# A change to a kernel

A Trainium2 kernel in raw Bass. Each change is traced through the code before it is run; then its result is given, and at the end why.

## The inputs

The reference program's inputs, by name, type and shape:

~~~text
x: float32 [3125, 256]
src: int32 [50000]
dst: int32 [50000]
edge_attr_64: float32 [50000, 64]
L0_gnn_W1: float32 [256, 256]
L0_gnn_b1: float32 [256]
L0_gnn_W2: float32 [256, 256]
L0_gnn_b2: float32 [256]
L0_gnn_W3: float32 [256, 256]
L0_gnn_b3: float32 [256]
L1_gnn_Wv: float32 [256, 256]
L1_gnn_bv: float32 [256]
L1_gnn_wq: float32 [256]
L1_gnn_bq: float32 []
L1_gnn_wk: float32 [256]
L1_gnn_bk: float32 []
L2_gnn_eps: float32 []
L2_gnn_ee_w1: float32 [64, 256]
L2_gnn_ee_b1: float32 [256]
L2_gnn_ee_w2: float32 [256, 256]
L2_gnn_ee_b2: float32 [256]
L2_gnn_w1: float32 [256, 1024]
L2_gnn_b1: float32 [1024]
L2_gnn_g1: float32 [1024]
L2_gnn_be1: float32 [1024]
L2_gnn_w2: float32 [1024, 1024]
L2_gnn_b2: float32 [1024]
L2_gnn_g2: float32 [1024]
L2_gnn_be2: float32 [1024]
L2_gnn_w3: float32 [1024, 256]
L2_gnn_b3: float32 [256]
L2_gnn_bn_g: float32 [256]
L2_gnn_bn_b: float32 [256]
L3_gnn_W1: float32 [256, 256]
L3_gnn_a1_src: float32 [256]
L3_gnn_a1_dst: float32 [256]
L3_gnn_b1: float32 [256]
L3_gnn_W2: float32 [256, 256]
L3_gnn_a2_src: float32 [256]
L3_gnn_a2_dst: float32 [256]
L3_gnn_b2: float32 [256]
~~~

## The kernel

This version passes the check below. Parts that the changes do not touch are left out, as marked.

~~~python
import numpy as np
from contextlib import ExitStack
import concourse.bass as bass
from concourse import mybir
F32 = mybir.dt.float32
F16 = mybir.dt.float16
BF16 = mybir.dt.bfloat16
I32 = mybir.dt.int32
U16 = mybir.dt.uint16
ALU = mybir.AluOpType
ACT = mybir.ActivationFunctionType
AX = mybir.AxisListType
N, D, E, EDIM, HID = 3125, 256, 50000, 64, 1024
P = 125
NB = N // P
NPAIR = E // (2 * P)
PAD = 128
LO = 2048.0
BIG = 1e30
LN_EPS = 1e-5
SLOPE = 0.2
GB = 5
NG = NB // GB
W, SUBS = 42, 3
NS = SUBS * NB
# ... lines 26 to 30 left out
def sb_of(nc, ctx):
    return lambda name, shape, dt: ctx.enter_context(nc.sbuf_tensor(name, shape, dt))
def sem_of(nc, ctx):
    def sem(name):
        TAKEN.append(nc.alloc_semaphore(name))
        return TAKEN[-1]
    return sem
# ... lines 38 to 43 left out
def stage_windows(nc, k, dst, srcT, dstT):
    with ExitStack() as ctx:
        sb, sem = sb_of(nc, ctx), sem_of(nc, ctx)
        H, T = NPAIR // 2, 4
# ... lines 48 to 64 left out
        s_in, s_tab, s_diag, s_row, s_win, s_out, s_ids = (sem(x) for x in (
            "w_in", "w_tables", "w_diag", "w_rows", "w_windows", "w_out", "w_ids"))
        rows = k.ps[0:NS, 0:2, 0:T * H].rearrange("p m (s h) -> p m s h", s=T)
        with nc.Block() as block:
# ... lines 69 to 161 left out
            def _(pe):
                pe.wait_ge(s_diag, 1)
                for m in range(2):
                    for s in range(T):
                        mm = pe.matmul(rows[:, m, s, :], ones[:, :], diag[:, m, s, :], start=(s == 0), stop=True,
                                       skip_group_check=True)
                mm.then_inc(s_row, 1)
def stage_edges(nc, k, eaT, ee_w1, ee_b1, x):
    SCALE = 16.0
    B_HI, B_LO = EDIM, 96
    FROM, MANY = range(2)
    HALF = 12
    with ExitStack() as ctx:
        sb, sem = sb_of(nc, ctx), sem_of(nc, ctx)
# ... lines 176 to 182 left out
        w_hi = sb("w_hi_e", [128, D], F16)
# ... lines 184 to 188 left out
        e_out = sb("e_out", [W, 2, SUBS, D + 1], F32)
        s_w, s_set, s_store, s_mstore, s_deg = (sem(x) for x in ("e_w", "e_set", "e_store", "e_mstore", "e_deg"))
        s_ea, s_fhi, s_fcopy, s_flo, s_mlp, s_r, s_hot, s_marks, s_acc, s_out_a, s_out_v, s_free, s_masks, s_mfree = (
# ... lines 192 to 198 stand in the diff
            return k.ps[0:W, 3 * h + 2, 64:64 + D + 1]
        def next_window(eng, regs, s):
            for n, reg in regs.items():
                eng.reg_load(reg, k.windows[0:1, 2 * s + n:2 * s + n + 1] if isinstance(s, int)
# ... lines 203 to 230 left out
        with nc.Block() as block:
            @block.sync
            def _(sp):
# ... lines 234 to 241 left out
                with sp.Fori(0, NS) as s:
# ... lines 243 to 245 left out
                    with sp.Fori(0, many) as _:
# ... lines 247 to 251 left out
                        sp.dma_start(ea[:, bass.ds(t % 2, 1)].rearrange("p a e -> p (a e)"),
                                     eaT[:, bass.ds(at_tile * P, 2 * P)]).then_inc(s_ea, 16)
                        sp.reg_add(done, done, 1)
                        sp.reg_add(tile, tile, 2)
                t = sp.snap(done)
                sp.wait_ge(s_flo, t + 1)
# ... lines 258 to 267 stand in the diff
                def body(b, side):
                    pool.wait_ge(s_out_a, b * SUBS + (SUBS + 2))
                    pool.wait_ge(s_out_v, b * SUBS + (SUBS + 2))
                    pool.sem_inc(s_seen, 1)
                    pool.dma_start(dram(k.a_dram, b), a_out[:, side].rearrange("p c n -> p (c n)")).then_inc(s_store, 16)
                    rows = dram(k.e_dram, b)
                    pool.dma_start(rows[0:2 * W].rearrange("(s p) d -> p s d", s=2), e_out[:, side, 0:2]).then_inc(s_store, 16)
# ... lines 275 to 280 stand in the diff
                    pool.wait_ge(s_mstore, b * 16 + 16)
                    pool.sem_inc(s_mfree, 1)
                body(0, 0)
# ... lines 284 to 290 stand in the diff
                dve.memset(w_in[EDIM:128, 1, :], 0.0)
                dve.drain().then_inc(s_set, 1)
                dve.memset(zero[:], 0.0)
                dve.memset(r[:, :, D:D + 1], SCALE)
# ... lines 295 to 317 left out
                def low_features():
                    t = dve.snap(done)
                    dve.wait_ge(s_fhi, t + 1)
                    dve.scalar_tensor_tensor(f_hilo[EDIM:128], slot_of(ea[EDIM:128], t), SCALE, f_hilo[EDIM:128], ALU.mult,
                                             ALU.subtract).then_inc(s_flo, 1)
# ... lines 323 to 402 left out
            def _(pe):
# ... lines 404 to 419 left out
                def body(s, h, part, b, side, half):
                    def visit(first):
# ... lines 422 to 434 left out
                        for i in range(2):
# ... lines 436 to 439 left out
                            mm.then_inc(s_used[i], 1)
                        pe.wait_ge(s_hot, t + 1)
                        pe.wait_ge(s_r, t + 1)
                        for i in range(2):
                            mm = pe.matmul(esum(h), dst_hot[:, i, :], r[:, i, :], start=False, stop=False,
                                           skip_group_check=True)
                        mm.then_inc(s_acc, 1)
# ... lines 447 to 457 left out
def at(s, lag, first=0):
    return not isinstance(s, int) or first <= s - lag < NB
def slot(s, lag, i):
    return (i - lag) % GB
BANK3 = (0, 1, 0, 1, 2)
def split(dve, hi, lo, x2048):
    dve.tensor_scalar(hi, x2048, 1.0 / LO, None, ALU.mult)
    dve.drain()
# ... lines 466 to 507 stand in the diff
    return t[:, bass.ds(b, 1), :].rearrange("p a n -> p (a n)")
def col(t, b):
    return t[:, b:b + 1] if isinstance(b, int) else t[:, bass.ds(b, 1)]
class Ring:
    def __init__(self, nc, ctx, name):
        self.tile = sb_of(nc, ctx)(name, [128, GB, N], F16)
        self.loaded = [sem_of(nc, ctx)(f"{name}{i}") for i in range(GB)]
        self.passes = 0
    def load(self, sp, k, i, b):
        src = k.a_dram[b] if isinstance(b, int) else k.a_dram[bass.ds(b, 1)].rearrange("a p n -> (a p) n")
        sp.dma_start(self.tile[:, i, :], src).then_inc(self.loaded[i], 16)
class Own:
    SCALE, TOP = 64.0, 256.0
    def __init__(self, nc, ctx, name, w, bias, rb1=None, eps=None):
        sb, sem = sb_of(nc, ctx), sem_of(nc, ctx)
        self.wt = sb(f"{name}_w", [128, 2, D], F32)
        self.brow = sb(f"{name}_bias", [P, D], F32)
        self.src = [w.rearrange("(h p) n -> p h n", h=2), row_bcast(bias, P, D)]
# ... lines 526 to 533 left out
        self.w_hi = sb(f"{name}_w_hi", [128, 2, D], F16)
        self.w_lo = sb(f"{name}_w_lo", [128, 2, D], F16)
        self.s_split = sem(f"{name}_split")
    def load(self, sp):
        for tile, src in zip(self.into, self.src):
            sp.dma_start(tile[:], src).then_inc(self.s_w, 16)
    def split(self, dve):
        dve.wait_ge(self.s_w, 16 * self.many)
        dve.tensor_scalar(self.w_hi[:], self.wt[:], self.SCALE, None, ALU.mult)
        dve.drain()
        dve.scalar_tensor_tensor(self.w_lo[:], self.wt[:], self.SCALE, self.w_hi[:], ALU.mult, ALU.subtract)
        dve.drain().then_inc(self.s_split, 1)
class Projection:
    def __init__(self, nc, ctx, name, w, bias, wq, wk, bq=None, bk=None):
        self.name, self.w, self.bias, self.wq, self.wk, self.bq, self.bk = name, w, bias, wq, wk, bq, bk
        sb = sb_of(nc, ctx)
# ... lines 550 to 556 left out
        sb = sb_of(nc, ctx)
# ... lines 558 to 560 left out
    def load(self, sp):
        sp.dma_start(self.wt[:, :, 0:D], self.w.rearrange("(h p) n -> p h n", h=2)).then_inc(self.s_w, 16)
        sp.dma_start(self.wqk[:, 0, :], row_bcast(self.wq, 128, D)).then_inc(self.s_w, 16)
        sp.dma_start(self.wqk[:, 1, :], row_bcast(self.wk, 128, D)).then_inc(self.s_w, 16)
        if self.bias is not None:
            sp.dma_start(self.brow[:], row_bcast(self.bias, P, D)).then_inc(self.s_w, 16)
            sp.dma_start(self.bqk[:, 0:1], row_bcast(self.bq, P, 1)).then_inc(self.s_w, 16)
            sp.dma_start(self.bqk[:, 1:2], row_bcast(self.bk, P, 1)).then_inc(self.s_w, 16)
# ... lines 569 to 588 left out
class MlpWeights:
    SCALE = 64.0
    MANY = 2 + HID // 128
    def __init__(self, nc, ctx, w):
        sb, sem = sb_of(nc, ctx), sem_of(nc, ctx)
        self.w1 = w["w1"].rearrange("(c p) n -> p c n", p=128)
        self.w2 = w["w2"].rearrange("(c p) n -> p c n", p=128)
        self.vectors = [w[v].rearrange("(c p) -> p c", p=128) for v in ("g1", "be1", "g2", "be2")]
        self.hi = sb("mw_hi", [128, self.MANY, HID], F16)
        self.lo = sb("mw_lo", [128, self.MANY, HID], F16)
        self.cols = sb("mw_cols", [128, 4, HID // 128], F32)
# ... lines 600 to 615 stand in the diff
        z = sb("z", [P, GB, D], F32)
        zmax = sb("zmax", [P, GB], F32)
        down = sb("down", [P, GB], F32)
        up = sb("up", [P, GB], F32)
        zt_hi = sb("zt_hi", [128, GB, 2, P], F16)
# ... lines 621 to 642 stand in the diff
                    for q in range(2):
                        sp.dma_start(staged[:, q], mw.w1[:, q]).then_inc(mw.s_in[q], 16)
# ... lines 645 to 746 stand in the diff
                    dve.tensor_scalar(zmax[:, i:i + 1], zmax[:, i:i + 1], 1e-30, None, ALU.max)
# ... lines 748 to 831 stand in the diff
        self.qmax = sb_of(nc, ctx)(f"{name}_qmax", [P, GB, P], F32)
        self.s_mask = [sem_of(nc, ctx)(f"{name}_mask{n}") for n in range(NG)]
        self.s_max = sem_of(nc, ctx)(f"{name}_max")
        self.counts = sb_of(nc, ctx)(f"{name}_counts", [128, NG, GB, GB * P], F16)
        self.s_cnt = [sem_of(nc, ctx)(f"{name}_cnt{n}") for n in range(NG)]
def piece(dram, g, n):
    src = dram[g * GB:(g + 1) * GB] if isinstance(g, int) else dram[bass.ds(g * GB, GB)]
    return src.rearrange("b p n -> p b n")[:, :, n * GB * P:(n + 1) * GB * P]
def stage_project(nc, k, name, mx, source, norm, pw):
    with ExitStack() as ctx:
        sb0, sem0 = sb_of(nc, ctx), sem_of(nc, ctx)
        sb = lambda n, s, d: sb0(f"{name}_{n}", s, d)
        sem = lambda n: sem0(f"{name}_{n}")
        wt, base, bias = pw.wt, pw.base, pw.bias
        if bias is not None:
            brow = pw.brow
# ... lines 848 to 851 left out
        s_x, s_tr, s_xt, s_y, s_h, s_var, s_root, s_shift, s_q, s_seen = (sem(x) for x in (
            "x", "tr", "xt", "y", "h", "var", "root", "shift", "q", "seen"))
        ps_t = [k.ps[:, m, 0:2 * P].rearrange("p (h n) -> p h n", h=2) for m in range(3)]
        ps_y = [k.ps[0:P, 3 + m, 0:D + 2] for m in range(3)]
        with nc.Block() as block:
            @block.sync
            def _(sp):
                for n in range(NG):
                    sp.dma_start(mx.masks[:, n], piece(k.m_dram, 0, n)).then_inc(mx.s_mask[n], 16)
                for n in range(NG):
                    sp.dma_start(mx.counts[:, n], piece(k.a_dram, 0, n)).then_inc(mx.s_cnt[n], 16)
                for n in range(NG):
                    sp.wait_ge(mx.s_max, GB * (n + 1) + 1)
                    sp.dma_start(mx.masks[:, n], piece(k.m_dram, 1, n)).then_inc(mx.s_mask[n], 16)
# ... lines 866 to 905 left out
            def _(dve):
# ... lines 907 to 912 left out
                def step(s, i, it=None):
# ... lines 914 to 920 left out
                    if at(s, 2):
                        b = s - 2
                        y = ps_y[BANK3[slot(s, 2, i)]]
                        dve.wait_ge(s_y, s - 1)
                        dve.scalar_tensor_tensor(blk(qk, b), y[:, D:D + 2], 1.0, base[:], ALU.mult,
                                                 ALU.add).then_inc(s_q, 1)
                        if bias is not None:
                            dve.tensor_tensor(blk(k.h, b)[:, 0:D], y[:, 0:D], brow[:], ALU.add).then_inc(s_h, 1)
# ... lines 929 to 950 left out
                for i in range(GB):
                    step(NB + i, i)
                dve.drain()
                for v, out in enumerate((k.q, k.kk)):
# ... lines 955 to 996 stand in the diff
    UNITS = (NB + 1) // 2
    with ExitStack() as ctx:
        sb0, sem0 = sb_of(nc, ctx), sem_of(nc, ctx)
        sb = lambda n, s, d: sb0(f"{name}_{n}", s, d)
        sem = lambda n: sem0(f"{name}_{n}")
        masks, qmax, s_mask, s_max = mx.masks, mx.qmax, mx.s_mask, mx.s_max
        counts, s_cnt = mx.counts, mx.s_cnt
        brow = sb("bias", [P, D], F32)
        top = sb("top", [P, GB], F32)
# ... lines 1006 to 1013 left out
        s_w, s_qmax, s_tr, s_rcol, s_bc, s_r, s_e, s_x, s_p, s_pv, s_out, s_set = (sem(v) for v in (
            "w", "qmax", "tr", "rcol", "bc", "r", "e", "x", "p", "pv", "out", "set"))
        s_relu = sem("relu")
        s_seen = sem("seen")
# ... lines 1018 to 1174 left out
                def turn(g):
                    pe.wait_ge(s_qmax, g + 1)
                    if not isinstance(g, int) or g >= 1:
                        pe.wait_ge(s_r, g)
                    many, one = spread(0)
                    for j in range(GB):
                        tr = pe.transpose(many[:, j, :] if j < 4 else one, qmax[:, j, :], k.ident[0:P, 0:P])
                    tr.then_inc(s_tr, 1)
# ... lines 1183 to 1206 left out
def stage_mlp(nc, k, w, mw):
    KH = HID // 128
    US, WS = 16.0, 64.0
    TOP = 256.0
    with ExitStack() as ctx:
        sb, sem = sb_of(nc, ctx), sem_of(nc, ctx)
# ... lines 1213 to 1218 left out
        rows = sb("m_rows", [P, 2, HID], F32)
# ... lines 1220 to 1230 left out
        mv = sb("m_mv", [P, 3, 2], F32)
# ... lines 1232 to 1234 left out
        s_w, s_in, s_tr0, s_ht = sem("m_w"), sem("m_in"), sem("m_tr0"), sem("m_ht")
        s_mm = [sem("m_mm1"), sem("m_mm2"), sem("m_mm3")]
        s_var = [sem("m_var1"), sem("m_var2"), sem("m_var3")]
        s_root = [sem("m_root1"), sem("m_root2"), sem("m_root3")]
        s_scale = [sem("m_scale1"), sem("m_scale2")]
        s_un = [sem("m_un1"), sem("m_un2")]
        s_tr = [sem("m_tr1"), sem("m_tr2")]
# ... lines 1242 to 1250 left out
        loops = sb("loops", [P, NB, P], F16)
# ... lines 1252 to 1313 left out
                def turn(l, b):
                    pe.wait_ge(s_un[l], b + 1)
                    for c in range(KH):
                        tr = pe.transpose(ps_u[:, c // 4, c % 4, :], un[:, l, c * 128:(c + 1) * 128], k.ident[0:P, 0:P])
                        if c % 4 == 3:
                            tr.then_inc(s_tr[l], 1)
# ... lines 1320 to 1548 left out
        sem = sem_of(nc, ctx)
        s_var, s_root, s_norm, s_store = sem("o_var"), sem("o_root"), sem("o_norm"), sem("o_store")
        rows = out.rearrange("(b p) d -> p b d", p=P)
        with nc.Block() as block:
            @block.scalar
            def _(act):
                act.wait_ge(s_var, 1)
                act.activation(k.rstd[:], k.rstd[:], ACT.Sqrt).then_inc(s_root, 1)
            @block.vector
            def _(dve):
                norm_factors(dve, k, s_var, s_root)
                for n in range(NG):
                    for b in range(n * GB, (n + 1) * GB):
                        norm_block(dve, k, blk(k.xs, b), b)
                    dve.drain().then_inc(s_norm, 1)
            @block.sync
            def _(sp):
                for n in range(NG):
                    sp.wait_ge(s_norm, n + 1)
                    sp.dma_start(rows[:, n * GB:(n + 1) * GB], groups_of(k.xs)[n]).then_inc(s_store, 16)
                sp.wait_ge(s_store, 16 * NG)
def program(nc, ins, outs):
    TAKEN.clear()
    with ExitStack() as ctx:
        sb = sb_of(nc, ctx)
        k = Core()
        k.ps = ctx.enter_context(nc.psum_tensor("ps", [128, 8, 512], F32))
        k.ident = sb("ident", [128, 128], F32)
        k.ident16 = sb("ident16", [P, P], F16)
        k.deg, k.deg1, k.dinv, k.dinv_lo, k.rstd, k.mean, k.q, k.kk, k.q_slope = (sb(v, [P, NB], F32) for v in (
            "deg", "deg1", "dinv", "dinv_lo", "rstd", "mean", "q", "kk", "q_slope"))
        k.xs = sb("xs", [P, NB, D], F32)
        k.stats = sb("stats", [P, NB, 6], F32)
        k.mv = sb("mv", [P, NB, 2], F32)
        k.windows_dram = nc.dram_tensor("windows_dram", (NS, 2), I32).ap()
        k.a_dram = nc.dram_tensor("a_dram", (NB, 128, N), F16).ap()
        k.m_dram = nc.dram_tensor("m_dram", (NB, 128, N), BF16).ap()
        k.e_dram = nc.dram_tensor("e_dram", (NB, P, D + 1), F32).ap()
# ... lines 1587 to 1598 left out
        p3 = Projection(nc, ctx, "p3", ins["L3_gnn_W1"], None, ins["L3_gnn_a1_src"], ins["L3_gnn_a1_dst"])
        p4 = Projection(nc, ctx, "p4", ins["L3_gnn_W2"], None, ins["L3_gnn_a2_src"], ins["L3_gnn_a2_dst"])
        first = ExitStack()
        p1 = Projection(nc, first, "p1", ins["L1_gnn_Wv"], ins["L1_gnn_bv"], ins["L1_gnn_wq"], ins["L1_gnn_wk"],
                        ins["L1_gnn_bq"], ins["L1_gnn_bk"])
        with ExitStack() as gcn:
            sbg = sb_of(nc, gcn)
# ... lines 1606 to 1615 stand in the diff
            mx = Maxima(nc, att, "m1")
            stage_project(nc, k, "p1", mx, k.xs, True, p1)
# ... lines 1618 to 1621 left out
        w = {v: ins["L2_gnn_" + v] for v in (
            "w1", "w2", "w3", "b1", "b2", "b3", "g1", "be1", "g2", "be2", "bn_g", "bn_b")}
        mw = MlpWeights(nc, mid, w)
        with ExitStack() as gin:
# ... lines 1626 to 1633 stand in the diff
        k.h = sb("h_att2", [P, NB, D + 1], F32)
        with ExitStack() as att:
# ... lines 1636 to 1648 left out
def kernel(**inputs):
# ... lines 1650 to 1658 left out
    ins = {n: nc.dram_tensor("in_" + n, v.shape, mybir.dt.from_np(v.dtype), kind="ExternalInput").ap()
# ... lines 1660 to 1664 left out
~~~

## The check

Each version is built for the chip and then run in the instruction-level simulator with its race detector on. The run must end, and the outputs must be finite and agree with the reference within bounds. A version can fail by a data race, a semaphore race, a deadlock, NaN or inf, wrong values, a read of memory that it has not written, or a refusal by the build. The simulator fills memory that was never written with NaN and refuses most reads of bytes that still belong to an earlier tile.

## Change 1, to the kernel above

~~~diff
--- before.py
+++ after.py
@@ -192,7 +192,7 @@
             sem(x) for x in ("e_ea", "e_fhi", "e_fcopy", "e_flo", "e_mlp", "e_r", "e_hot", "e_marks", "e_acc", "e_out_a",
                              "e_out_v", "e_free", "e_masks", "e_mfree"))
         s_used = [sem("e_used0"), sem("e_used1")]
-        s_seen, s_stored = sem("e_seen"), sem("e_stored")
+        s_seen = sem("e_seen")
         s_x = sem("e_x")
         mlp = k.ps[0:P, 6, :].rearrange("p (i f) -> p i f", i=2)
         def esum(h):
@@ -258,10 +258,6 @@
                 sp.wait_ge(s_fcopy, t + 1)
                 sp.wait_ge(s_ea, t * 16 + 16)
                 sp.dma_start(ea[:, bass.ds(t % 2, 1)].rearrange("p a e -> p (a e)"), eaT[:, 0:2 * P]).then_inc(s_ea, 16)
-                sp.wait_ge(s_stored, 1)
-                with nc.allow_non_contiguous_dma(reason="one column"):
-                    sp.dma_start(k.deg[:], k.e_dram[:, :, D].rearrange("b p -> p b")).then_inc(s_deg, 16)
-                sp.wait_ge(s_deg, 16)
             @block.gpsimd
             def _(pool):
                 pool.dma_start(k.xs[:], x.rearrange("(b p) d -> p b d", p=P)).then_inc(s_x, 16)
@@ -275,6 +271,8 @@
                     pool.dma_start(rows[2 * W:P], e_out[0:P - 2 * W, side, 2]).then_inc(s_store, 16)
                     pool.wait_ge(s_store, b * 48 + 48)
                     pool.sem_inc(s_free, 1)
+                    with nc.allow_non_contiguous_dma(reason="one column"):
+                        pool.dma_start(col(k.deg, b), rows[:, D:D + 1]).then_inc(s_deg, 16)
                     pool.wait_ge(s_masks, b + 2)
                     pool.sem_inc(s_seen, 1)
                     pool.dma_start(dram(k.m_dram, b), m_out[:]).then_inc(s_mstore, 16)
@@ -284,7 +282,7 @@
                 with pool.Fori(0, NB // 2) as it:
                     body(it * 2 + 1, 1)
                     body(it * 2 + 2, 0)
-                pool.sem_inc(s_stored, 1)
+                pool.wait_ge(s_deg, 16 * NB)
                 pool.wait_ge(s_x, 16)
             @block.vector
             def _(dve):
@@ -466,42 +464,6 @@
     return dve.scalar_tensor_tensor(lo, hi, -LO, x2048, ALU.mult, ALU.add)
 def groups_of(tile):
     return [tile[:, g * GB:(g + 1) * GB] for g in range(NG)]
-def stage_first_split(nc, k, ring, parts, owns):
-    with ExitStack() as ctx:
-        sb, sem = sb_of(nc, ctx), sem_of(nc, ctx)
-        g = sb("first_g", [P, NB, D], F32)
-        s_deg, s_root, s_g, s_hi = sem("f_deg"), sem("f_root"), sem("f_g"), sem("f_hi")
-        with nc.Block() as block:
-            @block.sync
-            def _(sp):
-                for i in range(GB):
-                    ring.load(sp, k, i, i)
-                for own in owns:
-                    own.load(sp)
-            @block.scalar
-            def _(act):
-                act.wait_ge(s_deg, 1)
-                act.activation(k.dinv[:], k.deg1[:], ACT.Sqrt).then_inc(s_root, 1)
-                for n, (src, out) in enumerate(zip(groups_of(g), groups_of(parts))):
-                    act.wait_ge(s_g, n + 1)
-                    act.mul(out[:, :, 0:D], src, 1.0 / LO).then_inc(s_hi, 1)
-            @block.vector
-            def _(dve):
-                dve.tensor_scalar(k.deg1[:], k.deg[:], 1.0, None, ALU.add).then_inc(s_deg, 1)
-                dve.wait_ge(s_root, 1)
-                dve.reciprocal(k.dinv[:], k.dinv[:])
-                dve.drain()
-                dve.tensor_scalar(k.dinv_lo[:], k.dinv[:], LO, None, ALU.mult)
-                dve.drain()
-                for n in range(NG + 1):
-                    if n < NG:
-                        scale = k.dinv_lo[:, n * GB:(n + 1) * GB].unsqueeze(2).to_broadcast([P, GB, D])
-                        dve.tensor_tensor(groups_of(g)[n], groups_of(k.xs)[n], scale, ALU.mult).then_inc(s_g, 1)
-                    if n >= 1:
-                        dve.wait_ge(s_hi, n)
-                        out = groups_of(parts)[n - 1]
-                        dve.scalar_tensor_tensor(out[:, :, D:2 * D], out[:, :, 0:D], -LO, groups_of(g)[n - 1],
-                                                 ALU.mult, ALU.add)
 def blk(t, b):
     if isinstance(b, int):
         return t[:, b, :]
@@ -600,16 +562,81 @@
         self.ymax = sb("mw_ymax", [P, NB], F32)
         self.s_in = [sem("mw_in0"), sem("mw_in1")]
         self.s_hi, self.s_lo, self.s_cols = sem("mw_hi"), sem("mw_lo"), sem("mw_cols")
-def stage_aggregate(nc, k, name, ring, last_pass, parts, finish, own, out_parts=None, mw=None, then=()):
-    gin = finish == "gin"
+def norm_factors(dve, k, s_var, s_root):
+    for b in range(NB):
+        dve.bn_aggr(k.mv[:, b, :], k.stats[:, b, :])
+    dve.drain()
+    dve.tensor_scalar(k.rstd[:], k.mv[:, :, 1], LN_EPS, None, ALU.add).then_inc(s_var, 1)
+    dve.tensor_copy(k.mean[:], k.mv[:, :, 0])
+    dve.wait_ge(s_root, 1)
+    dve.reciprocal(k.rstd[:], k.rstd[:])
+    dve.drain()
+def norm_block(dve, k, out, b):
+    return dve.tensor_scalar(out, blk(k.xs, b), col(k.mean, b), col(k.rstd, b), ALU.subtract, ALU.mult)
+def bank_of(i):
+    return i
+class Split:
+    def __init__(self, nc, ctx, name, normalise, scratch):
+        sem = sem_of(nc, ctx)
+        self.normalise, self.scratch = normalise, scratch
+        self.s_root, self.s_given, self.s_hi, self.s_g, self.s_lo, self.s_ready = (
+            sem(f"{name}_{v}") for v in ("root", "given", "hi", "g", "lo", "ready"))
+    def act(self, act, k, parts):
+        act.wait_ge(self.s_ready, 1)
+        root = k.rstd if self.normalise else k.dinv
+        act.activation(root[:], root[:] if self.normalise else k.deg1[:], ACT.Sqrt).then_inc(self.s_root, 1)
+        for n, out in enumerate(groups_of(parts)):
+            act.wait_ge(self.s_given, n + 1)
+            if not self.normalise:
+                act.mul(out[:, :, 0:D], self.scratch[n % 2], 1.0 / LO).then_inc(self.s_hi, 1)
+                continue
+            x = groups_of(k.xs)[n]
+            act.copy(out[:, :, 0:D], x).then_inc(self.s_hi, 1)
+            if n >= 2:
+                act.wait_ge(self.s_lo, (n - 1) * GB)
+            act.mul(self.scratch[n % 2], x, LO).then_inc(self.s_g, 1)
+    def dve_first(self, dve, k):
+        if self.normalise:
+            for b in range(NB):
+                dve.bn_aggr(k.mv[:, b, :], k.stats[:, b, :])
+            dve.drain()
+            dve.tensor_scalar(k.rstd[:], k.mv[:, :, 1], LN_EPS, None, ALU.add).then_inc(self.s_ready, 1)
+            dve.tensor_copy(k.mean[:], k.mv[:, :, 0])
+            dve.wait_ge(self.s_root, 1)
+            dve.reciprocal(k.rstd[:], k.rstd[:])
+        else:
+            dve.tensor_scalar(k.deg1[:], k.deg[:], 1.0, None, ALU.add).then_inc(self.s_ready, 1)
+            dve.wait_ge(self.s_root, 1)
+            dve.reciprocal(k.dinv[:], k.dinv[:])
+            dve.drain()
+            dve.tensor_scalar(k.dinv_lo[:], k.dinv[:], LO, None, ALU.mult)
+        dve.drain()
+    def dve_group(self, dve, k, parts, n):
+        if n < NG:
+            if self.normalise:
+                for b in range(n * GB, (n + 1) * GB):
+                    norm_block(dve, k, blk(k.xs, b), b)
+                dve.drain().then_inc(self.s_given, 1)
+            else:
+                scale = k.dinv_lo[:, n * GB:(n + 1) * GB].unsqueeze(2).to_broadcast([P, GB, D])
+                if n >= 2:
+                    dve.wait_ge(self.s_lo, (n - 1) * GB)
+                dve.tensor_tensor(self.scratch[n % 2], groups_of(k.xs)[n], scale, ALU.mult).then_inc(self.s_given, 1)
+        if n >= 1:
+            out = groups_of(parts)[n - 1]
+            dve.wait_ge(self.s_hi, n)
+            if self.normalise:
+                dve.wait_ge(self.s_g, n)
+            dve.scalar_tensor_tensor(out[:, :, D:2 * D], out[:, :, 0:D], -LO, self.scratch[(n - 1) % 2],
+                                     ALU.mult, ALU.add).then_inc(self.s_lo, GB)
+def stage_aggregate(nc, k, name, ring, passes, at_once, ahead, owns, mw=None, then=()):
+    gin = mw is not None
+    TAIL_A, TAIL_B, TAIL_C = 18, 21, 24
     with ExitStack() as ctx:
         sb0, sem0 = sb_of(nc, ctx), sem_of(nc, ctx)
         sb = lambda n, s, d: sb0(f"{name}_{n}", s, d)
         sem = lambda n: sem0(f"{name}_{n}")
         a_ring = ring.tile
-        before = ring.passes * NG * 16
-        ring.passes += 1
-        brow = own.brow
         for projection in then:
             projection.scratch(nc, ctx)
         z_lo = sb("z_lo", [P, 3, D], F32)
@@ -621,22 +648,30 @@
         zt_lo = sb("zt_lo", [128, GB, 2, P], F16)
         t = sb("t", [P, D], F32)
         g = sb("g", [P, D], F32)
-        s_agg, s_loop, s_zlo, s_top, s_zs, s_tr, s_zhi, s_ztlo, s_y, s_post = (sem(x) for x in (
-            "agg", "loop", "zlo", "top", "zs", "tr", "zhi", "ztlo", "y", "post"))
+        (s_agg, s_loop, s_zlo, s_top, s_zs, s_tr, s_zhi, s_ztlo, s_y, s_post, s_parts) = (
+            [sem(f"{x}{n}") for n in range(len(passes))]
+            for x in ("agg", "loop", "zlo", "top", "zs", "tr", "zhi", "ztlo", "y", "post", "parts"))
         ps_t = k.ps[:, 6, 0:2 * P].rearrange("p (h n) -> p h n", h=2)
         ps_y = k.ps[0:P, 7, 0:D]
         if gin:
             e_in = sb("e_in", [P, GB, D], F32)
             er = sb("er", [P, GB, D], F32)
-            rb1row, eps1 = own.rb1row, own.eps1
             s_e = [sem(f"e{i}") for i in range(GB)]
             s_er = sem("er")
             staged = sb("staged", [128, 2, HID], F32)
+            first_scratch = [z[:], er[:]]
+        else:
+            g_in = sb("g_in", [P, 2, GB, D], F32)
+            first_scratch = [g_in[:, 0], g_in[:, 1]]
+        prelude = Split(nc, ctx, f"{name}_split", gin, first_scratch)
+        rows_of = er if gin else z
         with nc.Block() as block:
             @block.sync
             def _(sp):
-                for projection in then:
-                    projection.load(sp)
+                for i in range(GB):
+                    ring.load(sp, k, i, i)
+                for own in owns:
+                    own.load(sp)
                 if gin:
                     for i in range(GB):
                         sp.dma_start(e_in[:, i, :], k.e_dram[i][:, 0:D]).then_inc(s_e[i], 16)
@@ -645,102 +680,137 @@
                     for n, v in enumerate(mw.vectors):
                         with nc.allow_non_contiguous_dma(reason="4 vectors of 1024"):
                             sp.dma_start(mw.cols[:, n, :], v).then_inc(mw.s_cols, 16)
-                with sp.Fori(1, NG) as it:
-                    for i in range(GB):
-                        b = it * GB + i
-                        sp.wait_ge(s_agg, it * GB + (i - GB + 1))
-                        ring.load(sp, k, i, b)
-                        if gin:
-                            sp.wait_ge(s_er, it * GB + (i - GB + 1))
-                            sp.dma_start(e_in[:, i, :], k.e_dram[bass.ds(b, 1), :, 0:D].rearrange("a p n -> (a p) n")).then_inc(s_e[i], 16)
-                        if gin and i >= 3:
-                            q = i - 3
-                            sp.wait_ge(mw.s_lo, it * 2 + (q - 1))
-                            sp.dma_start(staged[:, q], mw.w2[:, bass.ds(it * 2 + (q - 2), 1)].rearrange("p a n -> p (a n)")
-                                         ).then_inc(mw.s_in[q], 16)
+                for n in range(len(passes)):
+                    with sp.Fori(1, NG) as it:
+                        for i in range(GB):
+                            b = it * GB + i
+                            sp.wait_ge(s_agg[n], it * GB + (i - GB + 1))
+                            ring.load(sp, k, i, b)
+                            if gin:
+                                sp.wait_ge(s_er, it * GB + (i - GB + 1))
+                                sp.dma_start(e_in[:, i, :], k.e_dram[bass.ds(b, 1), :, 0:D].rearrange("a p n -> (a p) n")).then_inc(s_e[i], 16)
+                            if gin and i >= 3:
+                                q = i - 3
+                                sp.wait_ge(mw.s_lo, it * 2 + (q - 1))
+                                sp.dma_start(staged[:, q], mw.w2[:, bass.ds(it * 2 + (q - 2), 1)].rearrange("p a n -> p (a n)")
+                                             ).then_inc(mw.s_in[q], 16)
+                    if n < len(passes) - 1:
+                        for i in range(GB):
+                            sp.wait_ge(s_agg[n], NB - GB + i + 1)
+                            ring.load(sp, k, i, i)
                 if gin:
                     sp.wait_ge(mw.s_cols, 64)
-                if not last_pass:
-                    for i in range(GB):
-                        sp.wait_ge(s_agg, NB - GB + i + 1)
-                        ring.load(sp, k, i, i)
+            if then:
+                @block.gpsimd
+                def _(pool):
+                    for projection in then:
+                        projection.load(pool)
             @block.tensor
             def _(pe):
-                pe.wait_ge(own.s_split, 1)
-                def step(s, i, it=None):
-                    if at(s, 0):
-                        pe.wait_ge(s_loop, s + 1)
-                        bank = BANK3[i]
-                        for c in range(NB):
-                            mm = pe.matmul(k.ps[0:P, bank, :], a_ring[0:P, i, c * P:(c + 1) * P], parts[:, c, :],
-                                           start=(c == 0), stop=(c == NB - 1))
-                        mm.then_inc(s_agg, 1)
-                    if at(s, 1):
-                        j = slot(s, 1, i)
-                        src = er if gin else z
-                        pe.wait_ge(s_zs, s)
-                        if not isinstance(s, int) or s >= 2:
-                            pe.wait_ge(s_zhi, s - 1)
-                            pe.wait_ge(s_ztlo, s - 1)
-                        for h in range(2):
-                            tr = pe.transpose(ps_t[:, h, :], src[:, j, h * 128:(h + 1) * 128], k.ident[0:P, 0:P])
-                        tr.then_inc(s_tr, 1)
-                    if at(s, 2):
-                        j = slot(s, 2, i)
-                        pe.wait_ge(s_zhi, s - 1)
-                        pe.wait_ge(s_ztlo, s - 1)
-                        if not isinstance(s, int) or s >= 3:
-                            pe.wait_ge(s_post, s - 2)
-                        for h in range(2):
-                            for part_z, part_w in ((zt_hi, own.w_hi), (zt_hi, own.w_lo), (zt_lo, own.w_hi)):
-                                mm = pe.matmul(ps_y, part_z[:, j, h, :], part_w[:, h, :],
-                                               start=(h == 0 and part_z is zt_hi and part_w is own.w_hi),
-                                               stop=(h == 1 and part_z is zt_lo))
-                        mm.then_inc(s_y, 1)
-                for i in range(GB):
-                    step(i, i)
-                with pe.Fori(1, NG) as it:
-                    for i in range(GB):
-                        step(it * GB + i, i, it)
-                for i in range(2):
-                    step(NB + i, i)
+                def sums(n, s, i, first, end):
+                    parts = passes[n][0]
+                    if first == 0:
+                        pe.wait_ge(s_loop[n], s + 1)
+                    for c in range(first, end):
+                        mm = pe.matmul(k.ps[0:P, bank_of(i), :], a_ring[0:P, i, c * P:(c + 1) * P], parts[:, c, :],
+                                       start=(c == 0), stop=(c == NB - 1), skip_group_check=True)
+                    if end == NB:
+                        mm.then_inc(s_agg[n], 1)
+                def turn(n, s, i):
+                    pe.wait_ge(s_zs[n], s + 1)
+                    if not isinstance(s, int) or s >= 1:
+                        pe.wait_ge(s_zhi[n], s)
+                        pe.wait_ge(s_ztlo[n], s)
+                    for h in range(2):
+                        tr = pe.transpose(ps_t[:, h, :], rows_of[:, i, h * 128:(h + 1) * 128], k.ident[0:P, 0:P])
+                    tr.then_inc(s_tr[n], 1)
+                def weigh(n, s, i):
+                    own = owns[n]
+                    pe.wait_ge(s_zhi[n], s + 1)
+                    pe.wait_ge(s_ztlo[n], s + 1)
+                    if not isinstance(s, int) or s >= 1:
+                        pe.wait_ge(s_post[n], s)
+                    elif n >= 1:
+                        pe.wait_ge(s_post[n - 1], NB)
+                    for h in range(2):
+                        for part_z, part_w in ((zt_hi, own.w_hi), (zt_hi, own.w_lo), (zt_lo, own.w_hi)):
+                            mm = pe.matmul(ps_y, part_z[:, i, h, :], part_w[:, h, :],
+                                           start=(h == 0 and part_z is zt_hi and part_w is own.w_hi),
+                                           stop=(h == 1 and part_z is zt_lo))
+                    mm.then_inc(s_y[n], 1)
+                def opening(n, together):
+                    given = prelude.s_lo if n == 0 else s_parts[n - 1]
+                    def piece_of(first, end):
+                        pe.wait_ge(given, end)
+                        for s in range(together):
+                            sums(n, s, s, first, end)
+                    if n == 0:
+                        for m in range(NG):
+                            piece_of(m * GB, (m + 1) * GB)
+                    else:
+                        piece_of(0, TAIL_A)
+                        turn(n - 1, NB - 1, GB - 1)
+                        weigh(n - 1, NB - 2, GB - 2)
+                        piece_of(TAIL_A, TAIL_B)
+                        weigh(n - 1, NB - 1, GB - 1)
+                        piece_of(TAIL_B, TAIL_C)
+                        piece_of(TAIL_C, NB)
+                for n in range(len(passes)):
+                    together = at_once if n == 0 else ahead
+                    opening(n, together)
+                    pe.wait_ge(owns[n].s_split, 1)
+                    for s in range(together, GB):
+                        sums(n, s, s, 0, NB)
+                        for u in range(1 if s == together else s, s + 1):
+                            turn(n, u - 1, u - 1)
+                            if u >= 2:
+                                weigh(n, u - 2, u - 2)
+                    with pe.Fori(1, NG) as it:
+                        for i in range(GB):
+                            sums(n, it * GB + i, i, 0, NB)
+                            turn(n, it * GB + (i - 1), (i - 1) % GB)
+                            weigh(n, it * GB + (i - 2), (i - 2) % GB)
+                last = len(passes) - 1
+                turn(last, NB - 1, GB - 1)
+                weigh(last, NB - 2, GB - 2)
+                weigh(last, NB - 1, GB - 1)
             @block.scalar
             def _(act):
-                def step(s, i, it=0):
-                    if at(s, 0):
-                        act.wait_ge(s_agg, s + 1)
-                        act.mul(z_lo[:, BANK3[i], :], k.ps[0:P, BANK3[i], D:2 * D], 1.0 / LO).then_inc(s_zlo, 1)
-                    if at(s, 0):
-                        act.wait_ge(s_top, s + 1)
-                        rows = er if gin else z
-                        act.activation(rows[:, i, :], rows[:, i, :], ACT.Copy, scale=up[:, i:i + 1]).then_inc(s_zs, 1)
-                    if at(s, 1):
-                        act.wait_ge(s_tr, s)
-                        if not isinstance(s, int) or s >= GB + 1:
-                            act.wait_ge(s_y, s - GB)
-                        act.copy(zt_hi[:, slot(s, 1, i)], ps_t).then_inc(s_zhi, 1)
-                    if gin and it is not None and i in (1, 3):
-                        q = i // 2
-                        act.wait_ge(mw.s_in[q], it * 16 + 16)
-                        act.mul(blk(mw.hi, it * 2 + q), staged[:, q], mw.SCALE).then_inc(mw.s_hi, 1)
-                for i in range(GB):
-                    step(i, i)
-                with act.Fori(1, NG) as it:
+                prelude.act(act, k, passes[0][0])
+                for n in range(len(passes)):
+                    def step(s, i, it=0):
+                        if at(s, 0):
+                            act.wait_ge(s_agg[n], s + 1)
+                            act.mul(z_lo[:, BANK3[i], :], k.ps[0:P, bank_of(i), D:2 * D], 1.0 / LO).then_inc(s_zlo[n], 1)
+                            act.wait_ge(s_top[n], s + 1)
+                            act.activation(rows_of[:, i, :], rows_of[:, i, :], ACT.Copy, scale=up[:, i:i + 1]).then_inc(s_zs[n], 1)
+                        if at(s, 1):
+                            act.wait_ge(s_tr[n], s)
+                            if not isinstance(s, int) or s >= GB + 1:
+                                act.wait_ge(s_y[n], s - GB)
+                            act.copy(zt_hi[:, slot(s, 1, i)], ps_t).then_inc(s_zhi[n], 1)
+                        if gin and it is not None and i in (1, 3):
+                            q = i // 2
+                            act.wait_ge(mw.s_in[q], it * 16 + 16)
+                            act.mul(blk(mw.hi, it * 2 + q), staged[:, q], mw.SCALE).then_inc(mw.s_hi, 1)
                     for i in range(GB):
-                        step(it * GB + i, i, it)
-                step(NB, 0, None)
+                        step(i, i)
+                    with act.Fori(1, NG) as it:
+                        for i in range(GB):
+                            step(it * GB + i, i, it)
+                    step(NB, 0, None)
             @block.vector
             def _(dve):
-                own.split(dve)
-                if gin:
-                    dve.tensor_scalar(rb1row[:], rb1row[:], 0.0, None, ALU.max)
-                    dve.tensor_scalar(eps1[:], eps1[:], 1.0, None, ALU.add)
-                    dve.drain()
-                def loops(s, i, it):
-                    dve.wait_ge(ring.loaded[i], it * 16 + (before + 16))
+                def loops(n, s):
+                    if s >= NB:
+                        n, s = n + 1, s - NB
+                    if n == len(passes):
+                        return
+                    i = s % GB
+                    dve.wait_ge(ring.loaded[i], (n * NG + s // GB) * 16 + 16)
                     own_block = a_ring[0:P, i, s * P:(s + 1) * P]
-                    dve.tensor_tensor(own_block, own_block, k.ident16[:], ALU.add).then_inc(s_loop, 1)
-                def top(i, rows):
+                    dve.tensor_tensor(own_block, own_block, k.ident16[:], ALU.add).then_inc(s_loop[n], 1)
+                def top(n, i, rows):
                     dve.drain()
                     dve.tensor_reduce(zmax[:, i:i + 1], rows, AX.X, ALU.max, apply_absolute_value=True)
                     dve.drain()
@@ -748,84 +818,84 @@
                     dve.drain()
                     dve.reciprocal(up[:, i:i + 1], zmax[:, i:i + 1])
                     dve.drain()
-                    dve.tensor_scalar(up[:, i:i + 1], up[:, i:i + 1], own.TOP, None, ALU.mult).then_inc(s_top, 1)
-                def step(s, i, it=None):
-                    if at(s, 0):
-                        if s + 1 < NB:
-                            loops(s + 1, (i + 1) % GB, (s + 1) // GB)
+                    dve.tensor_scalar(up[:, i:i + 1], up[:, i:i + 1], Own.TOP, None, ALU.mult).then_inc(s_top[n], 1)
+                def step(n, s, i):
+                    finish, out_parts = passes[n][1:]
+                    own = owns[n]
+                    brow = own.brow
+                    if s < NB:
+                        loops(n, s + 3)
                         if gin:
-                            dve.wait_ge(s_e[i], 16 if it is None else it * 16 + 16)
-                            dve.tensor_tensor(er[:, i, :], e_in[:, i, :], rb1row[:], ALU.add).then_inc(s_er, 1)
-                        dve.wait_ge(s_zlo, s + 1)
-                        dve.tensor_tensor(z[:, i, :], k.ps[0:P, BANK3[i], 0:D], z_lo[:, BANK3[i], :], ALU.add)
-                        top(i, er[:, i, :] if gin else z[:, i, :])
-                    if at(s, 1):
-                        j = slot(s, 1, i)
-                        dve.wait_ge(s_zhi, s)
-                        if not isinstance(s, int) or s >= GB + 1:
-                            dve.wait_ge(s_y, s - GB)
-                        dve.tensor_tensor(zt_lo[:, j], ps_t, zt_hi[:, j], ALU.subtract).then_inc(s_ztlo, 1)
-                    if at(s, 2):
-                        b, j = s - 2, slot(s, 2, i)
+                            dve.wait_ge(s_e[i], (s // GB) * 16 + 16)
+                            dve.tensor_tensor(er[:, i, :], e_in[:, i, :], own.rb1row[:], ALU.add).then_inc(s_er, 1)
+                        dve.wait_ge(s_zlo[n], s + 1)
+                        dve.tensor_tensor(z[:, i, :], k.ps[0:P, bank_of(i), 0:D], z_lo[:, BANK3[i], :], ALU.add)
+                        top(n, i, rows_of[:, i, :])
+                    if 1 <= s <= NB:
+                        j = (i - 1) % GB
+                        dve.wait_ge(s_zhi[n], s)
+                        if s >= GB + 1:
+                            dve.wait_ge(s_y[n], s - GB)
+                        dve.tensor_tensor(zt_lo[:, j], ps_t, zt_hi[:, j], ALU.subtract).then_inc(s_ztlo[n], 1)
+                    if s >= 2:
+                        b, j = s - 2, (i - 2) % GB
                         if gin:
-                            dve.tensor_scalar(down[:, j:j + 1], zmax[:, j:j + 1], 1.0 / (own.SCALE * own.TOP), None, ALU.mult)
-                            dve.scalar_tensor_tensor(t[:], blk(k.xs, b), eps1[:, 0:1], z[:, j, :], ALU.mult, ALU.add)
+                            dve.tensor_scalar(down[:, j:j + 1], zmax[:, j:j + 1], 1.0 / (Own.SCALE * Own.TOP), None, ALU.mult)
+                            dve.scalar_tensor_tensor(t[:], blk(k.xs, b), own.eps1[:, 0:1], z[:, j, :], ALU.mult, ALU.add)
                             dve.drain()
                             dve.scalar_tensor_tensor(g[:], brow[:], col(k.deg1, b), t[:], ALU.mult, ALU.add)
                             dve.drain()
-                            dve.wait_ge(s_y, s - 1)
+                            dve.wait_ge(s_y[n], s - 1)
                             dve.scalar_tensor_tensor(blk(k.y, b), ps_y, down[:, j:j + 1], g[:], ALU.mult,
-                                                     ALU.add).then_inc(s_post, 1)
+                                                     ALU.add).then_inc(s_post[n], 1)
                             dve.drain()
                             dve.tensor_reduce(col(mw.ymax, b), blk(k.y, b), AX.X, ALU.max, apply_absolute_value=True)
                             return
-                        dve.scalar_tensor_tensor(down[:, j:j + 1], zmax[:, j:j + 1], 1.0 / (own.SCALE * own.TOP),
+                        dve.scalar_tensor_tensor(down[:, j:j + 1], zmax[:, j:j + 1], 1.0 / (Own.SCALE * Own.TOP),
                                                  col(k.dinv, b), ALU.mult, ALU.mult)
                         dve.drain()
-                        dve.wait_ge(s_y, s - 1)
+                        dve.wait_ge(s_y[n], s - 1)
                         dve.scalar_tensor_tensor(t[:], ps_y, down[:, j:j + 1], brow[:], ALU.mult,
-                                                 ALU.add).then_inc(s_post, 1)
+                                                 ALU.add).then_inc(s_post[n], 1)
                         dve.drain()
                         if finish == "gcn":
                             dve.tensor_scalar(g[:], t[:], 0.0, col(k.dinv_lo, b), ALU.max, ALU.mult)
                             dve.drain()
                             out = blk(out_parts, b)
                             split(dve, out[:, 0:D], out[:, D:2 * D], g[:])
+                            dve.drain().then_inc(s_parts[n], 1)
                         else:
                             dve.tensor_tensor(blk(k.xs, b), t[:], blk(k.xs, b), ALU.add)
                             dve.drain()
                             dve.bn_stats(blk(k.stats, b), blk(k.xs, b))
-                        dve.drain()
-                def low_weights(i, it=0):
+                            dve.drain()
+                def low_weights(it, i):
                     q = i // 2
                     dve.wait_ge(mw.s_hi, it * 2 + (q + 1))
                     dve.scalar_tensor_tensor(blk(mw.lo, it * 2 + q), staged[:, q], mw.SCALE, blk(mw.hi, it * 2 + q), ALU.mult,
                                              ALU.subtract).then_inc(mw.s_lo, 1)
-                loops(0, 0, 0)
-                for i in range(GB):
-                    step(i, i)
-                    if gin and i in (1, 3):
-                        low_weights(i)
-                for projection in then:
-                    projection.fold(dve)
-                for it in range(1, NG):
-                    for i in range(GB):
-                        step(it * GB + i, i, it)
-                        if gin and i in (1, 3):
-                            low_weights(i, it)
-                for i in range(2):
-                    step(NB + i, i)
-def norm_factors(dve, k, s_var, s_root):
-    for b in range(NB):
-        dve.bn_aggr(k.mv[:, b, :], k.stats[:, b, :])
-    dve.drain()
-    dve.tensor_scalar(k.rstd[:], k.mv[:, :, 1], LN_EPS, None, ALU.add).then_inc(s_var, 1)
-    dve.tensor_copy(k.mean[:], k.mv[:, :, 0])
-    dve.wait_ge(s_root, 1)
-    dve.reciprocal(k.rstd[:], k.rstd[:])
-    dve.drain()
-def norm_block(dve, k, out, b):
-    return dve.tensor_scalar(out, blk(k.xs, b), col(k.mean, b), col(k.rstd, b), ALU.subtract, ALU.mult)
+                prelude.dve_first(dve, k)
+                for m in range(NG + 1):
+                    prelude.dve_group(dve, k, passes[0][0], m)
+                    if m == 1:
+                        loops(0, 0)
+                        loops(0, 1)
+                        loops(0, 2)
+                owns[0].split(dve)
+                if gin:
+                    dve.tensor_scalar(owns[0].rb1row[:], owns[0].rb1row[:], 0.0, None, ALU.max)
+                    dve.tensor_scalar(owns[0].eps1[:], owns[0].eps1[:], 1.0, None, ALU.add)
+                    dve.drain()
+                for n in range(len(passes)):
+                    for s in range(NB + 2):
+                        step(n, s, s % GB)
+                        if gin and s % GB in (1, 3) and s < NB:
+                            low_weights(s // GB, s % GB)
+                        if s == 3 and n + 1 < len(passes):
+                            owns[n + 1].split(dve)
+                        if n == 1 and s == GB - 1:
+                            for projection in then:
+                                projection.fold(dve)
 class Maxima:
     def __init__(self, nc, ctx, name):
         self.masks = sb_of(nc, ctx)(f"{name}_masks", [128, NG, GB, GB * P], BF16)
@@ -955,42 +1025,6 @@
                     dve.tensor_copy(out[:], qk[:, :, v])
                 dve.drain()
                 dve.tensor_scalar(k.q_slope[:], k.q[:], SLOPE, None, ALU.mult)
-def stage_norm_split(nc, k, name, ring, parts, own):
-    with ExitStack() as ctx:
-        sem = lambda n: sem_of(nc, ctx)(f"{name}_{n}")
-        g = sb_of(nc, ctx)(f"{name}_g", [P, 2, GB, D], F32)
-        s_var, s_root, s_x, s_g, s_hi, s_lo = (sem(x) for x in ("var", "root", "x", "g", "hi", "lo"))
-        with nc.Block() as block:
-            @block.sync
-            def _(sp):
-                own.load(sp)
-                for i in range(GB):
-                    ring.load(sp, k, i, i)
-            @block.scalar
-            def _(act):
-                act.wait_ge(s_var, 1)
-                act.activation(k.rstd[:], k.rstd[:], ACT.Sqrt).then_inc(s_root, 1)
-                for n in range(NG):
-                    x, out = groups_of(k.xs)[n], groups_of(parts)[n]
-                    act.wait_ge(s_x, n + 1)
-                    act.copy(out[:, :, 0:D], x).then_inc(s_hi, 1)
-                    if n >= 2:
-                        act.wait_ge(s_lo, n - 1)
-                    act.mul(g[:, n % 2], x, LO).then_inc(s_g, 1)
-            @block.vector
-            def _(dve):
-                norm_factors(dve, k, s_var, s_root)
-                for n in range(NG + 1):
-                    if n < NG:
-                        for b in range(n * GB, (n + 1) * GB):
-                            norm_block(dve, k, blk(k.xs, b), b)
-                        dve.drain().then_inc(s_x, 1)
-                    if n >= 1:
-                        out = groups_of(parts)[n - 1]
-                        dve.wait_ge(s_hi, n)
-                        dve.wait_ge(s_g, n)
-                        dve.scalar_tensor_tensor(out[:, :, D:2 * D], out[:, :, 0:D], -LO, g[:, (n - 1) % 2],
-                                                 ALU.mult, ALU.add).then_inc(s_lo, 1)
 def stage_attention(nc, k, name, mx, finish, bias=None):
     GW = GB * P
     AHEAD, LEAD, E_SLOTS, P_SLOTS = 19, 7, 2, 4
@@ -1606,10 +1640,8 @@
             pa, pb = sbg("parts_a", [P, NB, 2 * D], F16), sbg("parts_b", [P, NB, 2 * D], F16)
             ring = Ring(nc, gcn, "a_ring")
             owns = [Own(nc, gcn, f"g{n}", ins[f"W{n}T"], ins[f"L0_gnn_b{n}"]) for n in (1, 2, 3)]
-            stage_first_split(nc, k, ring, pa, owns)
-            stage_aggregate(nc, k, "g1", ring, False, pa, "gcn", owns[0], out_parts=pb)
-            stage_aggregate(nc, k, "g2", ring, False, pb, "gcn", owns[1], out_parts=pa, then=[p1, p3, p4])
-            stage_aggregate(nc, k, "g3", ring, True, pa, "last", owns[2])
+            stage_aggregate(nc, k, "gcn", ring, [(pa, "gcn", pb), (pb, "gcn", pa), (pa, "last", None)], 3, 2, owns,
+                            then=[p1, p3, p4])
         recycle(nc)
         with ExitStack() as att:
             k.h = sb_of(nc, att)("h_att", [P, NB, D + 1], F32)
@@ -1626,8 +1658,7 @@
             pa = sb_of(nc, gin)("parts_c", [P, NB, 2 * D], F16)
             ring = Ring(nc, gin, "a_ring2")
             own = Own(nc, gin, "gi", ins["L2_gnn_ee_w2"], ins["L2_gnn_ee_b2"], ins["L2_gnn_ee_b1"], ins["L2_gnn_eps"])
-            stage_norm_split(nc, k, "p2", ring, pa, own)
-            stage_aggregate(nc, k, "gi", ring, True, pa, "gin", own, mw=mw)
+            stage_aggregate(nc, k, "gi", ring, [(pa, "gin", None)], 3, 2, [own], mw=mw)
         stage_mlp(nc, k, w, mw)
         mid.close()
         recycle(nc)
~~~

### Trace

1. Inventory in diff order.
   - `s_stored` goes. The sync load of `k.deg` becomes one Pool DMA per block into `col(k.deg, b)`, counted on `s_deg`.
   - `stage_first_split` and `stage_norm_split` go. `norm_factors` and `norm_block` move up. `Split` appears, with six semaphores and two scratch areas.
   - `stage_aggregate` takes all passes: semaphore lists per pass, sums in banks 0-4, `z_lo` still three slots, `g_in` new, `z`/`er` used as scratch for gin.
   - Sync loops over passes and Pool loads `then`. PE gets `sums/turn/weigh/opening`. DVE adds the identity three blocks ahead. The callers change.

2. Degree column. `rows[:, D:D+1]` is read after `pool.wait_ge(s_store, b * 48 + 48)`. Each body adds 16 three times (`a_dram`, rows 0:84, rows 84:125), so b=0 needs 48, b=12 needs 624 and b=24 needs 1200, all of which arrive. All 125 rows of column 256 are then in DRAM. Could several DMAs in flight on `s_deg` fool a wait? The Trainium skill (DMA) warns of this for intermediate counts, but the only wait is `16 * NB` = 400, the full sum of 25 DMAs. The old `s_stored` wait leaves with its increment. Closed.

3. Non-gin prelude. DVE writes `deg1`, increments `s_ready`; ACT takes the root into `dinv`; DVE inverts, drains, writes `dinv_lo`, drains. Group 0 writes `g_in[0]`; call 1 writes `g_in[1]`, waits `s_hi` 1, forms the low part and adds 5 to `s_lo`. Call 2 rewrites `g_in[0]` after `s_lo` >= 5, already met by call 1. ACT's read of `g_in[0]` ended before `s_hi` 1. Call 4 waits 15, met by calls 1 to 3. Call 5 brings 25, PE's last `given`. The same-engine read of scratch is covered, since `s_hi` n implies ACT waited `s_given` n.

4. `.then_inc(self.s_lo, GB)` adds 5 from a DVE instruction. Is that legal? The Trainium skill's overview says compute semaphores increment by 1. Whether the builder refuses 5 is not shown by the printed lines. If accepted, all waits are in multiples of 5 and fit. This stays an open doubt, of unknown builder behaviour.

5. Gin prelude. Scratch is `z` and `er`. ACT writes group 0 to `z`, 1 to `er`, 2 to `z` after `s_lo` >= 5, which DVE call 1 gives after reading `z`. Group 4 needs 15, given by call 3. DVE call 3 needs `s_g` 3, and ACT's group 2 needed only 5: no cycle. Does step 0 overwrite `er` while scratch is live? DVE's last scratch read is call 5, after `s_g` 5; `owns[0].split(dve)` with drains follows before the `er` write. Closed.

6. First pass on PE. `opening(0, 3)` waits `s_lo` 5, 10, 15, 20, 25 and writes banks 0, 1, 2. `sums` with `first == 0` waits `s_loop[0]` 1, 2, 3, given at m == 1, after `s_lo` 5 and on ring loads that sync issues first. Interleaved groups are in different banks, and `start` clears only its own 2 KiB bank (Trainium skill, PSUM). `skip_group_check=True` is set.
   - s=3 waits `s_loop` 4, the first act of DVE step 0. Then u=1,2,3: turn 0; turn 1, weigh 0; turn 2, weigh 1. turn 2 needs `s_zs` 3 and `s_ztlo` 2, both from step 2, which needs `s_zhi` 2 (turn 1 done). weigh 1 needs `s_post` 1, from step 2 with `s_y` 1 (weigh 0 done).
   - s=4: turn 3, weigh 2 with `s_post` 2 from step 3. Loop s=5: turn 4, weigh 3. Each block occurs once.

7. Lookahead of three. DVE step s waits for ring block s+3. Step 2 needs block 5, loaded after `s_agg` 1. Step 12 needs block 15, after `s_agg` 11, given by then. In gin, sync must also pass `s_er` and `mw.s_lo`: block 10 follows the block 9 items, `s_er` 5 and `mw.s_lo` 2; DVE asks for it at step 7, with both given by steps 4 and 3. Block 14 follows `mw.s_lo` 3, given at step 6 and needed at step 11. ACT at s=6 needs `s_in[0]` 32, issued at block 8 after `s_agg` 4, `s_er` 4, `s_lo` 1. No cycle.

8. Bank and slot reuse. `sums` of s overwrites bank s % 5 last used by s-5; `s_loop` s+1 comes from step s-3, after DVE read block s-5 in order and after ACT's `s_zlo`. `z_lo` slot 0 serves i=0 and 2, but ACT waits `s_top` of each block before the next, so DVE has read the former. Closed.

9. Pass change, n=1. Does PE write bank 0 while block 20 is being read? `s_parts[0]` 18 proves only step 19. But `sums` also waits `s_loop[1]` 1, raised by `loops(0, 25)` in step 22, after step 20 read bank 0. Bank 1 waits for step 23, after block 21 was read. The parts count alone would not close it; the loop count does.

10. Deadlock at the change. PE has turned through 23 and weighed through 22. Step 22 needs `s_y` 21, step 23 `s_y` 22, step 24 `s_y` 23: met. The reload of slots needs `s_agg[0]` 21..25: met. turn 24 needs `s_zs` 25 (step 24 top), `s_zhi` 24, `s_ztlo` 24 (turn 23 done). weigh 23 needs `s_post` 23, step 24. Piece 18-21 needs parts 21, step 22. weigh 24 needs `s_zhi` 25 from ACT `step(NB, 0, None)`, `s_ztlo` 25 and `s_post` 24 from step 25. Piece 21-24 needs parts 24, step 25; piece 24-25 needs parts 25, step 26 with `s_y` 25. All follow in order.

11. Parts buffers. Pass 1 writes `pa` from step (1,2); pass 0's reads of `pa` ended at `s_agg[0]` 25, seen through `s_zlo`. Pass 2 reads each `pa` block after its `s_parts[1]`, incremented on a drain after `split`. Weights: `owns[n+1].split` at s=3 precedes PE's `s_split` wait.

12. State carried over. `weigh(1, 0)` waits `s_post[0]` 25, so `ps_y` is free. `turn(1, 0)` waits for nothing on `ps_t`, but weigh 24 already waited `s_zhi` and `s_ztlo` 25. `zt_hi` slot 0 is rewritten after `s_tr[1]` 1, after PE saw parts 25, which needed `s_y[0]` 25. `ring.loaded[i]` targets (n*5 + s//5)*16+16: n=1, s=0 gives 96, the sixth load. n=2, s=24 gives 240, the fifteenth. Correct.

13. `projection.load(pool)` uses plain copies without cast; `fold` runs at n=1, s=4. Its body is left out. Space: `g_in` adds 10240 bytes per partition where `first_g` of 25600 stood in its own stage. Visible residents (`xs` 25600, parts 51200, ring 31250, owns 15360, scratch near 25700) leave tens of KiB under 208 KiB, with the projections' scratch unseen. Gin adds no tile.

14. Weighing. No fault was found. The riskiest access is PE's early write of banks 0 and 1 at a pass change, closed by `pe.wait_ge(s_loop[n], s + 1)`. Residual doubt lies in the increment of 5 and unseen allocations. The forecast is a pass.

Verdict before the run: it passes the check (chance of passing: 84 in 100).

### Result

The version passed the check. It also gave the right result on a Trainium2 chip.

## Why change 1 passed

A near version failed with a data race:

~~~text
RaceCondition: Single-core race (core 0)
WRITE(gcn_g_in) without proper synchronization with prior op READ(gcn_g_in) which is DVE instruction #2015, but this WRITE is only synchronized with DVE instructions through #2013.
Prior Instruction I-6910 : DVE TensorScalarPtr out=[dt.float16@parts_a_set+256:[[12800, 125], [512, 5], [1, 256]]] in=[dt.float16@parts_a_set:[[12800, 125], [512, 5], [1, 256]], -2048, dt.float32@gcn_g_in_set:[[2560, 125], [1, 1280]]] op0=AluOpType.mult reverse0=False op1=AluOpType.add reverse1=False apply_transpose=False is_tensor_scalar_addr=False is_scalar_tensor_tensor=True is_tensor_tensor_scan=False negate_second_output=False  update:S[gcn_split_lo]+=5
[cut]
~~~

From that version to this one:

~~~diff
--- before.py
+++ after.py
@@ -620,4 +620,6 @@
             else:
                 scale = k.dinv_lo[:, n * GB:(n + 1) * GB].unsqueeze(2).to_broadcast([P, GB, D])
+                if n >= 2:
+                    dve.wait_ge(self.s_lo, (n - 1) * GB)
                 dve.tensor_tensor(self.scratch[n % 2], groups_of(k.xs)[n], scale, ALU.mult).then_inc(self.s_given, 1)
         if n >= 1:
~~~

The easiest place to break is the reuse of `g_in`. Before the change, `stage_first_split` kept all 25 blocks in `g`, so no group overwrote another and no wait was needed. Now `first_scratch = [g_in[:, 0], g_in[:, 1]]` holds two groups, and group 2 is written over group 0.

In `dve_group`, call 1 reads `scratch[0]` in the `scalar_tensor_tensor` that ends in `.then_inc(self.s_lo, GB)`. Call 2 then writes `scratch[0]` with `dve.tensor_tensor`. Both are DVE instructions. Between them only `dve.wait_ge(self.s_lo, (n - 1) * GB)`, here 5, proves that the read has finished. For groups 3 and 4 it asks for 10 and 15, which calls 2 and 3 complete.

The near version lacks that wait. Its message names the read as DVE #2015, with output at `parts_a` offset 256, input `gcn_g_in` at offset 0 and `gcn_split_lo` +=5, which is call 1. The write is known only to follow DVE #2013; it is likely call 2's, as the message does not print it.

The deciding rule is the message's: queue order on DVE does not order a write behind an earlier read. The Trainium skill gives a measured case only for read after write. The near version on a chip: not run.

The trace in hindsight. The forecast was right. Step 3 decided it: "Call 2 rewrites `g_in[0]` after `s_lo` >= 5" names the access and the wait that the near version lacks. Its values recount: calls 1 to 5 bring 5, 10, 15, 20 and 25.

Step 14 ranks the early PE write of banks 0 and 1 as the riskiest; that hazard is real and closed, but the near version broke at step 3's place.

The result settles step 4's doubt: the build accepts a DVE increment of 5, and the message prints `+=5`. It also settles the space doubt of step 13, which rested on unseen allocations.

To carry over. When a full-size scratch buffer is cut to two alternating slots written and read by the same DVE queue, find for each rewrite a wait that the previous reader's completion satisfies, here `s_lo` at 5, 10 and 15.
